# A change to a kernel

A Trainium2 kernel in raw Bass. Each change is traced through the code before it is run; then its result is given, and at the end why.

## The inputs

From the reference program:

~~~python
kernel_name = 'mk_seq_postln_d2_jaxref_r8_f2ff04'
~~~

The reference program's inputs, by name, type and shape:

~~~text
L0_attn_x: float32 [2, 1024, 128]
L0_attn_Wq: float32 [128, 128]
L0_attn_bq: float32 [128]
L0_attn_Wk: float32 [128, 128]
L0_attn_bk: float32 [128]
L0_attn_Wv: float32 [128, 1024]
L0_attn_bv: float32 [1024]
L0_attn_gamma: float32 [128]
L0_attn_beta: float32 [128]
L0_ffn_w1_w: float32 [512, 128]
L0_ffn_w1_s: float32 [512]
L0_ffn_w2_w: float32 [512, 128]
L0_ffn_w2_s: float32 [512]
L0_ffn_h1_w: float32 [512, 512]
L0_ffn_h1_s: float32 [512]
L0_ffn_h2_w: float32 [512, 512]
L0_ffn_h2_s: float32 [512]
L0_ffn_w3_w: float32 [128, 512]
L0_ffn_w3_s: float32 [128]
L1_attn_Wq: float32 [128, 128]
L1_attn_Wk: float32 [128, 128]
L1_attn_Wv: float32 [128, 128]
L1_attn_conv_q: float32 [128, 4]
L1_attn_conv_k: float32 [128, 4]
L1_attn_conv_v: float32 [128, 4]
L1_attn_Wb: float32 [128, 4]
L1_attn_fir_short: float32 [4, 32, 3]
L1_attn_fir_long: float32 [4, 32, 31]
L1_attn_Wg: float32 [128, 4]
L1_attn_bg: float32 [4]
L1_attn_Wl: float32 [128, 12]
L1_attn_bl: float32 [12]
L1_attn_log_temp: float32 [4]
L1_attn_rms_w: float32 [32]
L1_attn_Wo: float32 [128, 128]
L1_ffn_k0: bool [256, 512]
L1_ffn_k1: bool [512, 512]
L1_ffn_k2: bool [512, 128]
L1_ffn_s0: float32 []
L1_ffn_s1: float32 []
L1_ffn_s2: float32 []
~~~

## The kernel

This version passes the check below. Parts that the changes do not touch are left out, as marked.

~~~python
import concourse.bass as bass
from concourse import mybir
from contextlib import ExitStack
F32, F32R, BF16, U8 = mybir.dt.float32, mybir.dt.float32r, mybir.dt.bfloat16, mybir.dt.uint8
ALU = mybir.AluOpType
ACT = mybir.ActivationFunctionType
AX = mybir.AxisListType
P = 128
D = 128
B, S = 2, 1024
NT = B * S // P
GT = 512
GROUPS = B * S // GT
# ... lines 14 to 16 left out
SCORE_SCALE = float(DK0) ** -0.5
FH = 512
FB = FH // P
LN_EPS = 1e-5
C = 32
CONV, FIRS, FIRL = 4, 3, 31
class Chain:
    def __init__(self, engine, semaphore, base=0):
        self.engine, self.semaphore, self.base, self.n = engine, semaphore, base, 0
    def __call__(self, instruction):
        self.n += 1
        instruction.then_inc(self.semaphore, 1)
        self.engine.wait_ge(self.semaphore, self.base + self.n)
# ... lines 30 to 41 left out
def program(nc, dr, out_dram, x_dram, q_scratch, k_scratch, ctx):
    def sb(name, shape, dt=F32):
        return ctx.enter_context(nc.sbuf_tensor(name, shape, dt))
    early = ExitStack()
    early_sems = []
    def sem(name):
        early_sems.append(early.enter_context(nc.semaphore(name)))
        return early_sems[-1]
    ps = ctx.enter_context(nc.psum_tensor("ps", [P, 8, 512], F32))
    X = sb("X", [P, NT, D])
    ident, ident_bf = sb("ident", [P, P]), sb("ident_bf", [P, P], BF16)
    neg_half = sb("neg_half", [P, 16])
# ... lines 54 to 60 left out
    bc = prep[:].rearrange("p (b c n e) -> p b c n e", b=B, c=4, n=8)
# ... lines 62 to 69 left out
    def sbw(name, shape, dt=F32):
        return ffn_weights.enter_context(nc.sbuf_tensor(name, shape, dt))
# ... lines 72 to 79 left out
    sub = ExitStack()
    def sb(name, shape, dt=F32):
# ... lines 82 to 105 left out
    one, bv_all = sb("one", [1, P]), sb("bv_all", [P, P])
# ... lines 107 to 113 left out
        stats_ready, rstd_ready, xn_ready = sem("stats_ready"), sem("rstd_ready"), sem("xn_ready")
# ... lines 115 to 124 left out
        dve_step, pool_step = sem("dve_step1"), sem("pool_step1")
# ... lines 126 to 304 left out
            def rstd(g):
                pool.wait_ge(stats_ready, g + 1)
                nc.gpsimd.tensor_tensor(rs[:, g, :], rs[:, g, :], neg_half[:, 0:4], ALU.pow).then_inc(rstd_ready, 1)
# ... lines 308 to 402 left out
            def normalise(g):
                dve.wait_ge(rstd_ready, g + 1)
                if g >= 2:
                    dve.wait_ge(xnT_psum, g - 1)
                for n in range(4):
                    last = nc.vector.tensor_scalar(xn[:, g % 2, n, :], X[:, 4 * g + n, :], mv[:, g, n, 0:1],
                                                   rs[:, g, n:n + 1], ALU.subtract, ALU.mult)
                last.then_inc(xn_ready, 1)
# ... lines 411 to 476 left out
            def transposes(g):
                pe.wait_ge(xn_ready, g + 1)
                if g >= 2:
                    pe.wait_ge(xnT_ready, g)
                for n in range(4):
                    last = nc.tensor.transpose(ps[:, T_BANK[g], P * n:P * n + P], xn[:, g % 2, n, :], ident[:])
                last.then_inc(xnT_psum, 1)
# ... lines 484 to 592 left out
    sub = ExitStack()
    def sb3(name, shape, dt=F32):
        return sub.enter_context(nc.sbuf_tensor(name, shape, dt))
    xt_hi, xt_lo = sb3("xt_hi", [P, GT], F32R), sb3("xt_lo", [P, GT], F32R)
    hf = sb3("hf", [P, FB, GT])
    h_hi, h_lo = sb3("h_hi", [P, 3, FB, GT], F32R), sb3("h_lo", [P, 3, FB, GT], F32R)
    y_feat = sb3("y_feat", [P, GT])
    mv2, st62, rs2 = sb3("mv2", [P, GROUPS, 4, 2]), sb3("st62", [P, GROUPS, 4, 6]), sb3("rs2", [P, GROUPS, 4])
    with nc.Block() as block:
        stats_ready, rstd_ready, x1_ready = sem("ln1_stats"), sem("ln1_rstd"), sem("x1_ready")
        stats2_ready, rstd2_ready, x2_ready = sem("ln2_stats"), sem("ln2_rstd"), sem("x2_ready")
        xT_psum, xT_hi, xT_lo = sem("x1T_psum"), sem("x1T_hi"), sem("x1T_lo")
        gate_psum, up_psum = sem("gate_psum"), sem("up_psum")
        silu_done, h_ready = sem("silu_done"), sem("h_ready")
        hid_psum = sem("hid_psum")
        hi_ready, lo_ready = sem("h_hi_ready"), sem("h_lo_ready")
        y_psum, y_scaled, yT_psum, y_added = sem("y_psum"), sem("y_scaled"), sem("yT_psum"), sem("y_added")
        dve_step, pool_step = sem("dve_step3"), sem("pool_step3")
        @block.scalar
        def _(act):
            def transposed(g):
                act.wait_ge(xT_psum, g + 1)
                nc.scalar.copy(xt_hi[:], ps[:, 1, :]).then_inc(xT_hi, 1)
# ... lines 616 to 625 left out
            def gelu(g, layer, o):
                act.wait_ge(hid_psum, 8 * g + 4 * (layer - 1) + o + 1)
                act.wait_ge(lo_ready, 12 * g + 4 * (layer - 1) + o + 1)
                bank, scale = ps[:, 4 * (layer - 1) + o, :], ffn_scale[:, 1 + layer, o:o + 1]
# ... lines 630 to 649 left out
        def _(pool):
            link = Chain(pool, pool_step)
            def rstd(g, stats, rstd_sem, mvt, rst):
                pool.wait_ge(stats, g + 1)
                link(nc.gpsimd.tensor_scalar(rst[:, g, :], mvt[:, g, :, 1], LN_EPS, None, ALU.add))
                nc.gpsimd.tensor_tensor(rst[:, g, :], rst[:, g, :], neg_half[:, 0:4], ALU.pow).then_inc(rstd_sem, 1)
            for g in range(GROUPS):
                rstd(g, stats_ready, rstd_ready, mv, rs)
            for g in range(GROUPS):
                rstd(g, stats2_ready, rstd2_ready, mv2, rs2)
        @block.vector
        def _(dve):
            link = Chain(dve, dve_step)
            def stats(g, ready, st, mvt):
                for n in range(4):
                    last = nc.vector.bn_stats(st[:, g, n, :], X[:, 4 * g + n, :])
                link(last)
                for n in range(4):
                    last = nc.vector.bn_aggr(mvt[:, g, n, :], st[:, g, n, :])
                last.then_inc(ready, 1)
            def normalise(g, rstd, ready, mvt, rst):
                dve.wait_ge(rstd, g + 1)
                for n in range(4):
                    tile = X[:, 4 * g + n, :]
                    last = nc.vector.tensor_scalar(tile, tile, mvt[:, g, n, 0:1], rst[:, g, n:n + 1], ALU.subtract, ALU.mult)
                last.then_inc(ready, 1)
            def transposed(g):
                dve.wait_ge(xT_hi, g + 1)
                nc.vector.tensor_tensor(xt_lo[:], ps[:, 1, :], xt_hi[:].bitcast(F32), ALU.subtract).then_inc(xT_lo, 1)
            def gated(g, o):
# ... lines 680 to 686 left out
            def add_y(g):
                dve.wait_ge(yT_psum, g + 1)
                x4 = X[:, 4 * g:4 * g + 4, :].rearrange("p n d -> p (n d)")
                nc.vector.tensor_tensor(x4, x4, ps[:, 6, :], ALU.add).then_inc(y_added, 1)
# ... lines 691 to 729 left out
        def _(pe):
# ... lines 731 to 737 left out
            def transposes(g):
                pe.wait_ge(x1_ready, g + 1)
                for n in range(4):
                    last = nc.tensor.transpose(ps[:, 1, P * n:P * n + P], X[:, 4 * g + n, :], ident[:])
                last.then_inc(xT_psum, 1)
# ... lines 743 to 753 left out
            def hidden(g, layer, w0):
# ... lines 755 to 785 left out
    with nc.Block() as block:
        @block.gpsimd
        def _(pool):
            for s in early_sems[0::4]:
                pool.sem_clear(s)
        @block.sync
        def _(sp):
            for s in early_sems[1::4]:
                sp.sem_clear(s)
        @block.scalar
        def _(act):
            for s in early_sems[2::4]:
                act.sem_clear(s)
        @block.vector
        def _(dve):
            for s in early_sems[3::4]:
                dve.sem_clear(s)
    early.close()
    def sem(name):
        return ctx.enter_context(nc.semaphore(name))
    sub = ExitStack()
    def sb4(name, shape, dt=F32):
        return sub.enter_context(nc.sbuf_tensor(name, shape, dt))
    def sem4(name, n=1):
        made = [ctx.enter_context(nc.semaphore(f"{name}{i}")) for i in range(n)]
        return made if n > 1 else made[0]
    def sb_kept(name, shape, dt=F32):
        return ctx.enter_context(nc.sbuf_tensor(name, shape, dt))
# ... lines 814 to 824 stand in the diff
    keep_local = sb4("keep_local", [P, NT, 4])
    xf = sb4("xf", [P, GT])
    x_hi, x_lo = sb4("x_hi4", [P, B, XCOLS], F32R), sb4("x_lo4", [P, B, XCOLS], F32R)
    mt = sb4("mt", [P, B, 4, 8, C])
    kq = sb4("kq", [P, 2, B * S])
    ks, qs = kq[:, 0, :], kq[:, 1, :]
    vpad = sb4("vpad", [P, B, S + FIRL - 1])
    sq = sb4("sq", [P, 2, GT])
    rn = xn[:].rearrange("p a n d -> p a (n d)")
    vtok = sb4("vtok", [P, NT, P])
# ... lines 835 to 843 stand in the diff
    blend = low[:].rearrange("p h (a n) e -> p (h a) (n e)", a=1)
    oss, ors = sb4("oss", [P, GROUPS, 16]), sb4("ors", [P, GROUPS, 16])
    osq, oT = (vk[:, 8 * i:8 * i + 4].rearrange("p n h a e -> p (n h a e)").rearrange("p (i t) -> p i t", i=2) for i in range(2))
    mv3, st63, rs3 = mv, st6, rs
# ... lines 848 to 854 left out
    def v_rows(g):
        return vpad[:, g // 2, FIRL - 1 + GT * (g % 2):FIRL - 1 + GT * (g % 2) + GT]
    def heads(ap):
        return ap.rearrange("p (n h e) -> p n h e", h=4, e=C)
# ... lines 859 to 864 stand in the diff
        diag_ready, wo_scaled = sem4("diag_ready"), sem4("wo_scaled")
        xT_psum, xf_ready, xhi_ready, xlo_ready = sem4("x2T_psum"), sem4("xf_ready"), sem4("xhi_ready"), sem4("xlo_ready")
        conv_psum, silu_done = sem4("conv_psum"), sem4("silu_done4")
        gates_psum, gates_biased, gates_exp, beta_ready, mix_done = (sem4("gates_psum"), sem4("gates_biased"), sem4("gates_exp"),
                                                                     sem4("beta_ready"), sem4("mix_done"))
        sq_ready, ss_psum, ln_done, rn_ready, normed = (sem4("sq_ready"), sem4("ss_psum"), sem4("ln_done"), sem4("rn_ready"),
                                                        sem4("qk_normed"))
        vtok_psum, vtok_ready, ktok_psum, ktok_ready, vb_ready, kb_ready = (
            sem4("vtok_psum"), sem4("vtok_ready"), sem4("ktok_psum"), sem4("ktok_ready"), sem4("vb_ready", 2), sem4("kb_ready", 2))
        tri_psum, att_psum, tri_masked, att_ready, low_ready = (sem4("tri_psum"), sem4("att_psum"), sem4("tri_masked"),
                                                                sem4("att_ready"), sem4("low_ready", 2))
        low_stored, low_in, inv_ready, inv_stored, inv_in = (sem4("low_stored", 2), sem4("low_in", 2), sem4("inv_ready", 2),
                                                             sem4("inv_stored", 2), sem4("inv_in", 2))
        fir_psum, fir_copied, fir_tok_psum, fir_tok_ready = sem4("fir_psum"), sem4("fir_copied"), sem4("fir_tok_psum"), sem4("fir_tok_ready")
        weighted = sem4("weighted")
        uw_psum, uw_ready, mg_psum, m_ready, g_ready, b_psum, b_ready = (
            sem4("uw_psum"), sem4("uw_ready"), sem4("mg_psum"), sem4("m_ready"), sem4("g_ready"), sem4("b_psum"), sem4("b_ready"))
        state_psum, state_ready, o_begun, o_psum = sem4("state_psum"), sem4("state_ready"), sem4("o_begun"), sem4("o_psum")
        local_ready = sem4("local_ready")
        blended, osq_ready, oss_ready, ors_ready, o_scaled = (sem4("blended"), sem4("osq_ready"), sem4("oss_ready"), sem4("ors_ready"),
                                                              sem4("o_scaled"))
# ... lines 886 to 891 stand in the diff
            sp.dma_start(fir_l[:], dr["L1_attn_fir_long"].rearrange("h c k -> (h c) k")).then_inc(rest_in, 16)
            sp.dma_start(wo1[:], dr["L1_attn_Wo"]).then_inc(rest_in, 16)
# ... lines 894 to 896 left out
            sp.dma_start(k1[:], dr["L1_ffn_k1"].rearrange("(a p) n -> p a n", p=P)).then_inc(signs_in, 16)
            sp.dma_start(k2[:], dr["L1_ffn_k2"].rearrange("(a p) n -> p a n", p=P)).then_inc(signs_in, 16)
# ... lines 899 to 906 left out
            for b in range(B):
                sp.wait_ge(inv_ready[b], 1)
# ... lines 909 to 914 stand in the diff
                n, m = j + 1, C - 1 - j
                part = prod[:, b, 0:n, 0:m]
                link(engine.tensor_tensor(part, lp[:, b, j + 1:C, j:j + 1].rearrange("p i o -> p o i").broadcast_to([P, n, m]),
                                          tp[:, b, 0:n, j:j + 1].broadcast_to([P, n, m]), ALU.mult))
# ... lines 919 to 926 left out
        def times_beta(engine, eng, g):
            for i, ready, done in ((0, vtok_ready, vb_ready), (1, ktok_ready, kb_ready)):
                eng.wait_ge(ready, g + 1)
                for n in range(4):
                    t = 4 * g + n
                    src = vtok[:, t, :].rearrange("p (h e) -> p h e", h=4) if i == 0 else ka[:, t, :, 0, :]
# ... lines 933 to 943 left out
        def _(dve):
# ... lines 945 to 955 left out
            def normalise(g, i):
                dve.wait_ge(rn_ready, 2 * g + i + 1)
                t = rows((ks, qs)[i], g)
                nc.vector.tensor_tensor(t, t, rn[:, i, :], ALU.mult).then_inc(normed, 1)
# ... lines 960 to 1020 left out
            def transitions(b):
                view = "p (n a e) -> p n a e"
                dve.wait_ge(mg_psum, b + 1)
                for c in range(4):
                    src = ps[:, c, :].rearrange(view, n=8, a=2)
# ... lines 1026 to 1028 left out
                for c in range(4):
                    src = ps[:, c, :].rearrange(view, n=8, a=2)
# ... lines 1031 to 1044 left out
            weigh(1)
            transitions(0)
# ... lines 1047 to 1067 stand in the diff
                g = FINAL[i]
                dve.wait_ge(osq_ready, i + 1)
                nc.vector.tensor_reduce(oss[:, g, :], osq[:, i % 2, :].rearrange("p (a e) -> p a e", e=C), AX.X, ALU.add).then_inc(oss_ready, 1)
            def scale_o(i):
                g = FINAL[i]
# ... lines 1073 to 1112 stand in the diff
            link(nc.gpsimd.memset(xf[:, 0:2 * (CONV - 1)], 0.0))
            for b in range(B):
                link(nc.gpsimd.tensor_copy(x_hi[:, b, 0:CONV - 1], xf[:, 0:CONV - 1]))
                link(nc.gpsimd.tensor_copy(x_lo[:, b, 0:CONV - 1], xf[:, 0:CONV - 1]))
# ... lines 1117 to 1123 left out
            nc.gpsimd.tensor_tensor(fir_diag[:, FIRL:TAPS, :], eye.broadcast_to([P, FIRS, C]),
                                    fir_s[:].rearrange("p (t o) -> p t o", o=1).broadcast_to([P, FIRS, C]), ALU.mult).then_inc(diag_ready, 1)
            nc.gpsimd.tensor_scalar(wo1[:], wo1[:], rmsw[:, 0:1], None, ALU.mult).then_inc(wo_scaled, 1)
# ... lines 1127 to 1132 left out
            link(nc.gpsimd.tensor_scalar(s_sign[:, 0:2], s_in[:, 0:2], 0.0, 2.0, ALU.is_ge, ALU.mult))
            link(nc.gpsimd.tensor_scalar(s_sign[:, 0:2], s_sign[:, 0:2], -1.0, None, ALU.add))
            link(nc.gpsimd.tensor_tensor(s_out[:, 0:2], s_in[:, 0:2], s_sign[:, 0:2], ALU.mult))
# ... lines 1136 to 1141 stand in the diff
                                               vtok[:, 4 * g:4 * g + 4, :].rearrange("p n (h e) -> p n h e", h=4),
                                               per_head(mixw[:, 4 * g:4 * g + 4, 0:12:3]), ALU.mult)
            link(last)
            for i, g in enumerate(FINAL):
                v4 = vtok[:, 4 * g:4 * g + 4, :].rearrange("p n (h e) -> p n h e", e=C)
# ... lines 1147 to 1159 stand in the diff
            act.wait_ge(padded, 1)
            def load_x(g):
                act.wait_ge(xT_psum, g + 1)
                if g >= 1:
                    act.wait_ge(gates_psum, g)
                nc.scalar.copy(xf[:], ps[:, 0, :]).then_inc(xf_ready, 1)
                cols = slice(CONV - 1 + GT * (g % 2), CONV - 1 + GT * (g % 2) + GT)
                nc.scalar.copy(x_hi[:, g // 2, cols], ps[:, 0, :]).then_inc(xhi_ready, 1)
            def norms(g, i):
# ... lines 1169 to 1173 left out
                nc.scalar.activation(rn[:, i, :], rn[:, i, :], ACT.Exp, scale=-0.5).then_inc(rn_ready, 1)
            def vtok_copy(g):
                act.wait_ge(vtok_psum, g + 1)
                nc.scalar.copy(vtok[:, 4 * g:4 * g + 4, :].rearrange("p n d -> p (n d)"), ps[:, 0, :]).then_inc(vtok_ready, 1)
# ... lines 1178 to 1204 left out
            for k in range(2):
                for h in range(4):
                    act.wait_ge(fir_tok_psum, 4 * k + h + 1)
                    nc.scalar.copy(filtered[:, k, h, :], ps[:, 4 * k + h, :]).then_inc(fir_tok_ready, 1)
            for b in range(B):
# ... lines 1210 to 1216 left out
                last.then_inc(b_ready, 1)
            def squares(i):
                act.wait_ge(blended, i + 1)
                if i >= 2:
                    act.wait_ge(oss_ready, i - 1)
                nc.scalar.activation(osq[:, i % 2, :], blend[:, FINAL[i], :], ACT.Square).then_inc(osq_ready, 1)
            def norms_of_o(i):
                g = FINAL[i]
                act.wait_ge(oss_ready, i + 1)
# ... lines 1226 to 1243 stand in the diff
                if g >= 3:
                    pe.wait_ge(ktok_ready, g - 2)
                for n in range(4):
                    last = nc.tensor.transpose(ps[:, 0, P * n:P * n + P], X[:, 4 * g + n, :], ident[:])
                last.then_inc(xT_psum, 1)
# ... lines 1249 to 1356 left out
            def per_chunk(cols, lhs, rhs, place):
                for n in range(8):
                    for i in range(16):
                            c, h = i % 4, (i + i // 4) % 4
                            r = slice(32 * c, 32 * c + 32)
                            bank, o = place(n, c)
# ... lines 1363 to 1377 stand in the diff
                pe.wait_ge(inv_in[b], 16)
                pe.wait_ge(vb_ready[b], 2)
# ... lines 1380 to 1393 left out
                pe.wait_ge(b_ready, b + 1)
# ... lines 1395 to 1397 left out
            pe.wait_ge(o_begun, B)
            def outputs(n, i):
                for b in range(B):
                    for h in range(4):
                        f, c = slice(32 * h, 32 * h + 32), (h + i) % 4
                        last = nc.tensor.matmul(o_region(b, n, c, h), qs[f, chunk(8 * b + n, c)], state[f, 4 * n + c, b, :], start=False,
                                                stop=True, skip_group_check=True)
                return last
# ... lines 1406 to 1412 stand in the diff
                    for h in range(4):
                        f = slice(32 * h, 32 * h + 32)
# ... lines 1415 to 1601 stand in the diff
    from concourse import mybir as _mybir
    from concourse.bass_utils import run_bass_kernel_spmd as _run
# ... lines 1604 to 1621 left out
~~~

## The check

Each version is built for the chip and then run in the instruction-level simulator with its race detector on. The run must end, and the outputs must be finite and agree with the reference within bounds. A version can fail by a data race, a semaphore race, a deadlock, NaN or inf, wrong values, a read of memory that it has not written, or a refusal by the build. The simulator fills memory that was never written with NaN and refuses most reads of bytes that still belong to an earlier tile.

## Change 1, to the kernel above

~~~diff
--- before.py
+++ after.py
@@ -814,11 +814,15 @@
     k0, k1, k2 = sb_kept("k0", [P, 2, FH], U8), sb_kept("k1", [P, FB, FH], U8), sb_kept("k2", [P, FB, D], U8)
     sw0 = sb_kept("sw0", [P, FH], F32R)
     s_in, s_out, s_sign = sb_kept("s_in", [P, 3]), sb_kept("s_out", [P, 3]), sb_kept("s_sign", [P, 2])
+    s_twice = sb_kept("s_twice", [P, 1])
     XCOLS = S + CONV - 1
     TAPS = FIRL + FIRS
+    STEPS = 31
+    inv_flat = sb4("inv_flat", [P, B, 3, C * C])
+    tT = sb4("tT", [P, B, C, C])
+    fir_diag = sb4("fir_diag", [P, TAPS, C])
     wo1 = sb4("wo1", [P, P])
     fir_s, fir_l = sb4("fir_s", [P, FIRS]), sb4("fir_l", [P, FIRL])
-    fir_diag = sb4("fir_diag", [P, TAPS, C])
     rmsw = sb4("rmsw", [P, 1])
     gates, mixw = sb4("gates", [P, NT, 8]), sb4("mixw", [P, NT, 12])
     gmax, gsum = sb4("gmax", [P, NT, 4]), sb4("gsum", [P, NT, 4])
@@ -835,9 +839,7 @@
     ka = sb4("ka", [P, NT, 4, 2, C])
     vk = sb4("vk", [P, NT, 4, 2, C])
     low = sb4("low", [P, 4, NT, C])
-    inv_flat = sb4("inv_flat", [P, B, 3, C * C])
     lp, tp, prod = (inv_flat[:, :, i].rearrange("p b (i e) -> p b i e", i=C) for i in range(3))
-    tT = sb4("tT", [P, B, C, C])
     state = sb4("state", [P, 33, B, C])
     filtered = sb4("filtered", [P, 2, 4, GT])
     filtered_tok = filtered[:].rearrange("p k h (n g e) -> p k g n h e", n=4, g=4)
@@ -859,6 +861,18 @@
     def per_head(ap):
         return ap.rearrange("p n (h o) -> p n h o", o=1).broadcast_to([P, ap.shape[1], 4, C])
     FINAL = (0, 2, 1, 3)
+    sub.close()
+    last_stage = ExitStack()
+    def sb5(name, shape, dt=F32):
+        return last_stage.enter_context(nc.sbuf_tensor(name, shape, dt))
+    h_hi, h_lo = sb5("h_hi5", [P, 2, FB, GT], F32R), sb5("h_lo5", [P, 2, FB, GT], F32R)
+    y_feat = sb5("y_feat5", [P, GT])
+    mv4, st64, rs4 = sb5("mv4", [P, GROUPS, 4, 2]), sb5("st64", [P, GROUPS, 4, 6]), sb5("rs4", [P, GROUPS, 4])
+    x_hi_flat, x_lo_flat = x_hi[:].rearrange("p b c -> p (b c)"), x_lo[:].rearrange("p b c -> p (b c)")
+    sw1 = x_hi_flat[:, 0:FB * FH].rearrange("p (k n) -> p k n", k=FB)
+    sw2 = x_lo_flat[:, 0:FB * D].rearrange("p (k n) -> p k n", k=FB)
+    xt_hi, xt_lo = x_lo_flat[:, GT:2 * GT], x_lo_flat[:, 2 * GT:3 * GT]
+    OT_BANK, Y4_BANK, X3T_BANK = 2, 3, (2, 1, 1, 1)
     with nc.Block() as block:
         rest_in, signs_in = sem4("rest_in"), sem4("signs_in")
         padded, temp_exp = sem4("padded"), sem4("temp_exp")
@@ -886,6 +900,12 @@
         oT_psum, oT_ready, y_psum, stats_ready, rstd_ready, x3_ready = (
             sem4("oT_psum"), sem4("oT_ready"), sem4("y4_psum"), sem4("ln3_stats"), sem4("ln3_rstd"), sem4("x3_ready"))
         dve_step, pool_step = sem4("dve_step4"), sem4("pool_step4")
+        gated, y4_added = sem4("o_gated"), sem4("y4_added")
+        signs_ready = sem4("signs_ready")
+        x3T_psum, x3T_hi, x3T_lo = sem4("x3T_psum"), sem4("x3T_hi"), sem4("x3T_lo")
+        hid_psum, hi_ready, lo_ready = sem4("hid5_psum", 2), sem4("h5_hi_ready"), sem4("h5_lo_ready")
+        y5_psum, y5_scaled, y5T_psum, y5_added = sem4("y5_psum"), sem4("y5_scaled"), sem4("y5T_psum"), sem4("y5_added")
+        stats5_ready, rstd5_ready, out_ready, stored = sem4("ln4_stats"), sem4("ln4_rstd"), sem4("out_ready"), sem4("stored")
         @block.sync
         def _(sp):
             sp.dma_start(fir_s[:], dr["L1_attn_fir_short"].rearrange("h c k -> (h c) k")).then_inc(rest_in, 16)
@@ -909,6 +929,11 @@
                 sp.dma_start(inv_dram[b].rearrange("h n c e i -> (h n c) e i"), tp[:, b]).then_inc(inv_stored[b], 16)
                 sp.wait_ge(inv_stored[b], 16)
                 sp.dma_start(tT[:, b], inv_dram[b].rearrange("h n c e i -> (c e) (h n) i")).then_inc(inv_in[b], 16)
+            out_tiles = out_dram.rearrange("(n p) d -> p n d", p=P)
+            for i, g in enumerate(FINAL):
+                sp.wait_ge(out_ready, i + 1)
+                sp.dma_start(out_tiles[:, 4 * g:4 * g + 4, :], X[:, 4 * g:4 * g + 4, :]).then_inc(stored, 16)
+            sp.wait_ge(stored, 16 * GROUPS)
         def invert(engine, eng, link, b):
             eng.wait_ge(low_in[b], 16)
             for j in range(C - 1):
@@ -1047,21 +1072,17 @@
             weigh(2)
             weigh(3)
             transitions(1)
-            dve.wait_ge(b_ready, B)
-            for j in range(32):
-                added = bc[:, :, j % 4, j // 4, :]
-                if j == 0:
-                    nc.vector.tensor_copy(state[:, 1], added).then_inc(state_ready, 1)
-                else:
-                    dve.wait_ge(state_psum, j)
-                    nc.vector.tensor_tensor(state[:, j + 1], ps[:, j % 2, 0:B * C].rearrange("p (b e) -> p b e", b=B), added,
-                                            ALU.add).then_inc(state_ready, 1)
             def blend_global(i):
                 g = FINAL[i]
-                dve.wait_ge(o_psum, 1)
-                nc.vector.tensor_tensor(heads(blend[:, g, :]), ps[:, 4:8, P * g:P * g + P].rearrange("p h (n e) -> p n h e", e=C), per_head(gates[:, 4 * g:4 * g + 4, 4:8]), ALU.mult).then_inc(dve_step, 1)
-                link.n += 1
-                dve.wait_ge(dve_step, link.n)
+                dve.wait_ge(o_psum, i // 2 + 1)
+                for a in range(2):
+                    src = ps[:, 4 + 2 * (i // 2):6 + 2 * (i // 2), 256 * a + P * (i % 2):256 * a + P * (i % 2) + P]
+                    last = nc.vector.tensor_tensor(heads(blend[:, g, :])[:, :, 2 * a:2 * a + 2, :], src.rearrange("p k (n e) -> p n k e", e=C),
+                                                   per_head(gates[:, 4 * g:4 * g + 4, 4:8])[:, :, 2 * a:2 * a + 2, :], ALU.mult)
+                last.then_inc(gated, 1)
+            def blend_local(i):
+                g = FINAL[i]
+                dve.wait_ge(gated, i + 1)
                 dve.wait_ge(local_ready, i + 1)
                 nc.vector.tensor_tensor(blend[:, g, :], blend[:, g, :], vtok[:, 4 * g:4 * g + 4, :].rearrange("p n d -> p (n d)"), ALU.add).then_inc(blended, 1)
             def sum_squares(i):
@@ -1073,40 +1094,117 @@
                 dve.wait_ge(ors_ready, i + 1)
                 b3 = blend[:, g, :].rearrange("p (a e) -> p a e", e=C)
                 nc.vector.tensor_tensor(b3, b3, ors[:, g, :].rearrange("p (a o) -> p a o", o=1).broadcast_to([P, 16, C]), ALU.mult).then_inc(o_scaled, 1)
-            def residual(i):
+            def add_y4(i):
                 g = FINAL[i]
                 dve.wait_ge(y_psum, i + 1)
                 x4 = X[:, 4 * g:4 * g + 4, :].rearrange("p n d -> p (n d)")
-                link(nc.vector.tensor_tensor(x4, x4, ps[:, i % 2, :], ALU.add))
-                for n in range(4):
-                    last = nc.vector.bn_stats(st63[:, g, n, :], X[:, 4 * g + n, :])
+                nc.vector.tensor_tensor(x4, x4, ps[:, Y4_BANK, :], ALU.add).then_inc(y4_added, 1)
+            def statistics(i, added, st, mvt, ready):
+                g = FINAL[i]
+                dve.wait_ge(added, i + 1)
+                for n in range(4):
+                    last = nc.vector.bn_stats(st[:, g, n, :], X[:, 4 * g + n, :])
                 link(last)
                 for n in range(4):
-                    last = nc.vector.bn_aggr(mv3[:, g, n, :], st63[:, g, n, :])
-                last.then_inc(stats_ready, 1)
-            def last_norm(i):
+                    last = nc.vector.bn_aggr(mvt[:, g, n, :], st[:, g, n, :])
+                last.then_inc(ready, 1)
+            def normalise_rows(i, rstd, mvt, rst, ready):
                 g = FINAL[i]
-                dve.wait_ge(rstd_ready, i + 1)
+                dve.wait_ge(rstd, i + 1)
                 for n in range(4):
                     tile = X[:, 4 * g + n, :]
-                    last = nc.vector.tensor_scalar(tile, tile, mv3[:, g, n, 0:1], rs3[:, g, n:n + 1], ALU.subtract, ALU.mult)
-                last.then_inc(x3_ready, 1)
-            blend_global(0)
-            blend_global(1)
-            sum_squares(0)
-            for i in range(GROUPS):
-                if i + 2 < GROUPS:
-                    blend_global(i + 2)
+                    last = nc.vector.tensor_scalar(tile, tile, mvt[:, g, n, 0:1], rst[:, g, n:n + 1], ALU.subtract, ALU.mult)
+                last.then_inc(ready, 1)
+            def stats3(i):
+                statistics(i, y4_added, st63, mv3, stats_ready)
+            def norm3(i):
+                normalise_rows(i, rstd_ready, mv3, rs3, x3_ready)
+            def transposed(i):
+                dve.wait_ge(x3T_hi, i + 1)
+                nc.vector.scalar_tensor_tensor(xt_lo, ps[:, X3T_BANK[i], :], s_sign[:, 0:1], xt_hi.bitcast(F32), ALU.mult, ALU.subtract).then_inc(x3T_lo, 1)
+            def rests(i, layer, blocks):
+                for o in blocks:
+                    dve.wait_ge(hi_ready, 8 * i + 4 * layer + o + 1)
+                    nc.vector.scalar_tensor_tensor(h_lo[:, layer, o, :], ps[:, 4 * layer + o, :], 0.0, h_hi[:, layer, o, :].bitcast(F32),
+                                                   ALU.max, ALU.subtract).then_inc(lo_ready, 1)
+            def add_y5(i):
+                g = FINAL[i]
+                dve.wait_ge(y5T_psum, i + 1)
+                x4 = X[:, 4 * g:4 * g + 4, :].rearrange("p n d -> p (n d)")
+                nc.vector.tensor_tensor(x4, x4, ps[:, 6, :], ALU.add).then_inc(y5_added, 1)
+            def stats5(i):
+                statistics(i, y5_added, st64, mv4, stats5_ready)
+            def norm5(i):
+                normalise_rows(i, rstd5_ready, mv4, rs4, out_ready)
+            dve.wait_ge(b_ready, B)
+            for j in range(STEPS):
+                added = bc[:, :, j % 4, j // 4, :]
+                if j == 0:
+                    nc.vector.tensor_copy(state[:, 1], added).then_inc(state_ready, 1)
+                else:
+                    dve.wait_ge(state_psum, j)
+                    nc.vector.tensor_tensor(state[:, j + 1], ps[:, j % 2, 0:B * C].rearrange("p (b e) -> p b e", b=B), added,
+                                            ALU.add).then_inc(state_ready, 1)
+                if j == 20:
+                    blend_global(0)
+                if j == 21:
+                    blend_local(0)
+                if j == 22:
+                    blend_global(1)
+                if j == 23:
+                    sum_squares(0)
+                if j == 24:
+                    blend_local(1)
+                if j == 25:
+                    scale_o(0)
+                if j == 26:
+                    sum_squares(1)
+                if j == 28:
+                    scale_o(1)
+            add_y4(0)
+            stats3(0)
+            blend_global(2)
+            blend_global(3)
+            norm3(0)
+            add_y4(1)
+            stats3(1)
+            transposed(0)
+            rests(0, 0, range(FB))
+            norm3(1)
+            blend_local(2)
+            rests(0, 1, (0,))
+            sum_squares(2)
+            rests(0, 1, (1,))
+            transposed(1)
+            scale_o(2)
+            blend_local(3)
+            rests(0, 1, (2,))
+            sum_squares(3)
+            rests(0, 1, (3,))
+            scale_o(3)
+            add_y4(2)
+            rests(1, 0, range(FB))
+            stats3(2)
+            for i in range(1, GROUPS):
+                add_y5(i - 1)
+                if i == 1:
+                    norm3(2)
+                rests(i, 1, (0, 1))
                 if i + 1 < GROUPS:
-                    sum_squares(i + 1)
-                scale_o(i)
-                if i >= 1:
-                    residual(i - 1)
-                if i >= 2:
-                    last_norm(i - 2)
-            residual(GROUPS - 1)
-            last_norm(GROUPS - 2)
-            last_norm(GROUPS - 1)
+                    transposed(i + 1)
+                rests(i, 1, (2, 3))
+                if i == 1:
+                    add_y4(3)
+                    stats3(3)
+                stats5(i - 1)
+                if i + 1 < GROUPS:
+                    rests(i + 1, 0, range(FB))
+                if i == 1:
+                    norm3(3)
+                norm5(i - 1)
+            add_y5(GROUPS - 1)
+            stats5(GROUPS - 1)
+            norm5(GROUPS - 1)
         @block.gpsimd
         def _(pool):
             link = Chain(pool, pool_step)
@@ -1136,6 +1234,12 @@
             link(nc.gpsimd.tensor_scalar(s_out[:, 2:3], s_in[:, 2:3], 8.0, None, ALU.mult))
             link(nc.gpsimd.tensor_tensor(s_out[:, 2:3], s_out[:, 2:3], s_out[:, 0:1], ALU.mult))
             link(nc.gpsimd.tensor_tensor(s_out[:, 2:3], s_out[:, 2:3], s_out[:, 1:2], ALU.mult))
+            link(nc.gpsimd.tensor_scalar(s_twice[:], s_sign[:, 1:2], 2.0, None, ALU.mult))
+            pool.wait_ge(conv_psum, 3 * GROUPS)
+            for k in range(FB):
+                last = nc.gpsimd.tensor_scalar(sw1[:, k, :], k1[:, k, :], s_twice[:, 0:1], s_sign[:, 1:2], ALU.mult, ALU.subtract)
+            last.then_inc(signs_ready, 1)
+            nc.gpsimd.tensor_scalar(sw2, k2[:], 2.0, -1.0, ALU.mult, ALU.add).then_inc(signs_ready, 1)
             pool.wait_ge(mix_done, 1)
             for g in FINAL:
                 last = nc.gpsimd.tensor_tensor(vtok[:, 4 * g:4 * g + 4, :].rearrange("p n (h e) -> p n h e", h=4),
@@ -1147,13 +1251,16 @@
                 pool.wait_ge(weighted, i + 1)
                 link(nc.gpsimd.tensor_tensor(v4, v4, filtered_tok[:, 0, g], ALU.add))
                 nc.gpsimd.tensor_tensor(v4, v4, filtered_tok[:, 1, g], ALU.add).then_inc(local_ready, 1)
-            def rstd(i):
+            def rstd(i, stats, mvt, rst, ready):
                 g = FINAL[i]
-                pool.wait_ge(stats_ready, i + 1)
-                link(nc.gpsimd.tensor_scalar(rs3[:, g, :], mv3[:, g, :, 1], LN_EPS, None, ALU.add))
-                nc.gpsimd.tensor_tensor(rs3[:, g, :], rs3[:, g, :], neg_half[:, 0:4], ALU.pow).then_inc(rstd_ready, 1)
+                pool.wait_ge(stats, i + 1)
+                link(nc.gpsimd.tensor_scalar(rst[:, g, :], mvt[:, g, :, 1], LN_EPS, None, ALU.add))
+                nc.gpsimd.tensor_tensor(rst[:, g, :], rst[:, g, :], neg_half[:, 0:4], ALU.pow).then_inc(ready, 1)
+            for i in range(3):
+                rstd(i, stats_ready, mv3, rs3, rstd_ready)
+            rstd(3, stats_ready, mv3, rs3, rstd_ready)
             for i in range(GROUPS):
-                rstd(i)
+                rstd(i, stats5_ready, mv4, rs4, rstd5_ready)
         @block.scalar
         def _(act):
             nc.scalar.activation(temp[:], temp[:], ACT.Exp, scale=-1.0).then_inc(temp_exp, 1)
@@ -1226,18 +1333,53 @@
                 nc.scalar.activation(ors[:, g, :], oss[:, g, :], ACT.Ln, scale=1.0 / C, bias=eps_rms[:, 0:1]).then_inc(ln_done, 1)
                 act.wait_ge(ln_done, 2 * GROUPS + i + 1)
                 nc.scalar.activation(ors[:, g, :], ors[:, g, :], ACT.Exp, scale=-0.5).then_inc(ors_ready, 1)
-            squares(0)
-            squares(1)
-            norms_of_o(0)
-            for i in range(GROUPS):
-                if i + 1 < GROUPS:
-                    norms_of_o(i + 1)
+            def load_oT(i):
                 act.wait_ge(oT_psum, i + 1)
                 if i >= 2:
                     act.wait_ge(y_psum, i - 1)
-                nc.scalar.copy(oT[:, i % 2, :], ps[:, 2 + i % 2, :]).then_inc(oT_ready, 1)
-                if i + 2 < GROUPS:
-                    squares(i + 2)
+                nc.scalar.copy(oT[:, i % 2, :], ps[:, OT_BANK, :]).then_inc(oT_ready, 1)
+            def transposed(i):
+                act.wait_ge(x3T_psum, i + 1)
+                nc.scalar.activation(xt_hi, ps[:, X3T_BANK[i], :], ACT.Copy, scale=s_sign[:, 0:1]).then_inc(x3T_hi, 1)
+            def relus(i, layer, blocks):
+                for o in blocks:
+                    act.wait_ge(hid_psum[layer], 4 * i + o + 1)
+                    nc.scalar.activation(h_hi[:, layer, o, :], ps[:, 4 * layer + o, :], ACT.Relu).then_inc(hi_ready, 1)
+            def scale_y5(i):
+                act.wait_ge(y5_psum, i + 1)
+                if i >= 1:
+                    act.wait_ge(y5T_psum, i)
+                nc.scalar.activation(y_feat[:], ps[:, 7, :], ACT.Copy, scale=s_out[:, 2:3]).then_inc(y5_scaled, 1)
+            squares(0)
+            norms_of_o(0)
+            squares(1)
+            norms_of_o(1)
+            load_oT(0)
+            load_oT(1)
+            transposed(0)
+            relus(0, 0, range(FB))
+            squares(2)
+            relus(0, 1, (0,))
+            norms_of_o(2)
+            relus(0, 1, (1,))
+            transposed(1)
+            squares(3)
+            relus(0, 1, (2,))
+            load_oT(2)
+            norms_of_o(3)
+            relus(0, 1, (3,))
+            relus(1, 0, range(FB))
+            scale_y5(0)
+            for i in range(1, GROUPS):
+                relus(i, 1, (0, 1))
+                if i == 1:
+                    load_oT(3)
+                if i + 1 < GROUPS:
+                    transposed(i + 1)
+                relus(i, 1, (2, 3))
+                if i + 1 < GROUPS:
+                    relus(i + 1, 0, range(FB))
+                scale_y5(i)
         @block.tensor
         def _(pe):
             def transposes(g):
@@ -1363,15 +1505,15 @@
                             last = nc.tensor.matmul(ps[32 * h:32 * h + 32, bank, o:o + cols], lhs(r, n, h), rhs(r, n, h), start=True, stop=True)
                 return last
             def o_region(b, n, c, h):
-                t = 8 * b + n
-                return ps[32 * c:32 * c + 32, 4 + h, C * t:C * t + C]
+                o = 256 * (h // 2) + P * b + C * (n % 4)
+                return ps[32 * c:32 * c + 32, 4 + 2 * (n // 4) + h % 2, o:o + C]
             def begin_outputs(b):
                 for n in range(8):
                     for h in range(4):
                         for c in range(4):
                             r = slice(32 * c, 32 * c + 32)
                             last = nc.tensor.matmul(o_region(b, n, c, h), ka[r, 8 * b + n, h, 1, :], uw(b, r, n, h)[:, 0:32],
-                                                    start=(b == 0 and n == 0), stop=False, skip_group_check=True)
+                                                    start=(b == 0 and n % 4 == 0 and h < 2), stop=False, skip_group_check=True)
                 last.then_inc(o_begun, 1)
             pe.wait_ge(fir_tok_ready, 8)
             for b in range(B):
@@ -1406,7 +1548,25 @@
             pe.wait_ge(g_ready, B)
             pe.wait_ge(m_ready, B)
             pe.wait_ge(b_ready, B)
-            for j in range(1, 32):
+            def o_to_features(i, tiles):
+                g = FINAL[i]
+                pe.wait_ge(o_scaled, i + 1)
+                if i >= 1:
+                    pe.wait_ge(oT_ready, i)
+                for n in tiles:
+                    last = nc.tensor.transpose(ps[:, OT_BANK, P * n:P * n + P], blend[:, g, P * n:P * n + P], ident[:])
+                if tiles[-1] == 3:
+                    last.then_inc(oT_psum, 1)
+            def project(i, tiles):
+                pe.wait_ge(oT_ready, i + 1)
+                if i >= 1:
+                    pe.wait_ge(y4_added, i)
+                for n in tiles:
+                    last = nc.tensor.matmul(ps[:, Y4_BANK, P * n:P * n + P], oT[:, i % 2, P * n:P * n + P], wo1[:], start=True, stop=True)
+                if tiles[-1] == 3:
+                    last.then_inc(y_psum, 1)
+            pe.wait_ge(wo_scaled, 1)
+            for j in range(1, STEPS):
                 n, c = j // 4, j % 4
                 pe.wait_ge(state_ready, j)
                 for b in range(B):
@@ -1415,187 +1575,86 @@
                         last = nc.tensor.matmul(ps[f, j % 2, C * b:C * b + C], mt[f, b, c, n, :], state[f, j, b, :], start=True, stop=True)
                 last.then_inc(state_psum, 1)
                 if n >= 1:
-                    outputs(n - 1, c)
+                    last = outputs(n - 1, c)
+                if j == 19:
+                    last.then_inc(o_psum, 1)
+                if j == 27:
+                    o_to_features(0, (0, 1))
+                if j == 28:
+                    o_to_features(0, (2, 3))
+                if j == 30:
+                    project(0, (0, 1))
+            pe.wait_ge(state_ready, STEPS)
+            outputs(6, 3)
+            project(0, (2, 3))
             for i in range(4):
                 last = outputs(7, i)
             last.then_inc(o_psum, 1)
-            pe.wait_ge(wo_scaled, 1)
-            def project(i):
+            o_to_features(1, (0, 1, 2, 3))
+            def x3_transposes(i):
                 g = FINAL[i]
-                pe.wait_ge(oT_ready, i + 1)
-                if i >= 2:
-                    pe.wait_ge(stats_ready, i - 1)
-                else:
-                    pe.wait_ge(state_ready, 32)
-                for n in range(4):
-                    last = nc.tensor.matmul(ps[:, i % 2, P * n:P * n + P], oT[:, i % 2, P * n:P * n + P], wo1[:], start=True, stop=True)
-                last.then_inc(y_psum, 1)
-            for i in range(GROUPS):
-                g = FINAL[i]
-                pe.wait_ge(o_scaled, i + 1)
-                if i >= 2:
-                    pe.wait_ge(oT_ready, i - 1)
-                for n in range(4):
-                    last = nc.tensor.transpose(ps[:, 2 + i % 2, P * n:P * n + P], blend[:, g, P * n:P * n + P], ident[:])
-                last.then_inc(oT_psum, 1)
-                if i >= 1:
-                    project(i - 1)
-            project(GROUPS - 1)
-    sub.close()
-    sub = ExitStack()
-    def sb5(name, shape, dt=F32):
-        return sub.enter_context(nc.sbuf_tensor(name, shape, dt))
-    sw1, sw2 = sb5("sw1", [P, FB, FH], F32R), sb5("sw2", [P, FB, D], F32R)
-    xt_hi, xt_lo = sb5("xt_hi5", [P, GT], F32R), sb5("xt_lo5", [P, GT], F32R)
-    y_feat, s_twice = sb5("y_feat5", [P, GT]), sb5("s_twice", [P, 1])
-    h_hi, h_lo = sb5("h_hi5", [P, 2, FB, GT], F32R), sb5("h_lo5", [P, 2, FB, GT], F32R)
-    mv4, st64, rs4 = sb5("mv4", [P, GROUPS, 4, 2]), sb5("st64", [P, GROUPS, 4, 6]), sb5("rs4", [P, GROUPS, 4])
-    with nc.Block() as block:
-        signs_ready = sem("signs_ready")
-        xT_psum, xT_hi, xT_lo = sem("x3T_psum"), sem("x3T_hi"), sem("x3T_lo")
-        hid_psum = [sem(f"hid5_psum{i}") for i in range(2)]
-        hi_ready, lo_ready = sem("h5_hi_ready"), sem("h5_lo_ready")
-        y_psum, y_scaled, yT_psum, y_added = sem("y5_psum"), sem("y5_scaled"), sem("y5T_psum"), sem("y5_added")
-        stats_ready, rstd_ready, out_ready, stored = sem("ln4_stats"), sem("ln4_rstd"), sem("out_ready"), sem("stored")
-        dve_step, pool_step = sem("dve_step5"), sem("pool_step5")
-        @block.sync
-        def _(sp):
-            out_tiles = out_dram.rearrange("(n p) d -> p n d", p=P)
-            for g in range(GROUPS):
-                sp.wait_ge(out_ready, g + 1)
-                sp.dma_start(out_tiles[:, 4 * g:4 * g + 4, :], X[:, 4 * g:4 * g + 4, :]).then_inc(stored, 16)
-            sp.wait_ge(stored, 16 * GROUPS)
-        @block.scalar
-        def _(act):
-            def transposed(g):
-                act.wait_ge(xT_psum, g + 1)
-                nc.scalar.activation(xt_hi[:], ps[:, 1, :], ACT.Copy, scale=s_sign[:, 0:1]).then_inc(xT_hi, 1)
-            def relus(g, layer, blocks):
-                for o in blocks:
-                    act.wait_ge(hid_psum[layer], 4 * g + o + 1)
-                    nc.scalar.activation(h_hi[:, layer, o, :], ps[:, 4 * layer + o, :], ACT.Relu).then_inc(hi_ready, 1)
-            transposed(0)
-            relus(0, 0, range(FB))
-            for g in range(GROUPS):
-                relus(g, 1, (0, 1))
-                if g + 1 < GROUPS:
-                    transposed(g + 1)
-                relus(g, 1, (2, 3))
-                if g + 1 < GROUPS:
-                    relus(g + 1, 0, range(FB))
-                act.wait_ge(y_psum, g + 1)
-                if g >= 1:
-                    act.wait_ge(yT_psum, g)
-                nc.scalar.activation(y_feat[:], ps[:, 7, :], ACT.Copy, scale=s_out[:, 2:3]).then_inc(y_scaled, 1)
-        @block.gpsimd
-        def _(pool):
-            link = Chain(pool, pool_step)
-            def rstd(g):
-                pool.wait_ge(stats_ready, g + 1)
-                link(nc.gpsimd.tensor_scalar(rs4[:, g, :], mv4[:, g, :, 1], LN_EPS, None, ALU.add))
-                nc.gpsimd.tensor_tensor(rs4[:, g, :], rs4[:, g, :], neg_half[:, 0:4], ALU.pow).then_inc(rstd_ready, 1)
-            link(nc.gpsimd.tensor_scalar(s_twice[:], s_sign[:, 1:2], 2.0, None, ALU.mult))
-            nc.gpsimd.tensor_scalar(sw1[:], k1[:], s_twice[:, 0:1], s_sign[:, 1:2], ALU.mult, ALU.subtract).then_inc(signs_ready, 1)
-            nc.gpsimd.tensor_scalar(sw2[:], k2[:], 2.0, -1.0, ALU.mult, ALU.add).then_inc(signs_ready, 1)
-            for g in range(GROUPS):
-                rstd(g)
-        @block.vector
-        def _(dve):
-            link = Chain(dve, dve_step)
-            def transposed(g):
-                dve.wait_ge(xT_hi, g + 1)
-                nc.vector.scalar_tensor_tensor(xt_lo[:], ps[:, 1, :], s_sign[:, 0:1], xt_hi[:].bitcast(F32), ALU.mult, ALU.subtract).then_inc(xT_lo, 1)
-            def normalise(g):
-                dve.wait_ge(rstd_ready, g + 1)
-                for n in range(4):
-                    tile = X[:, 4 * g + n, :]
-                    last = nc.vector.tensor_scalar(tile, tile, mv4[:, g, n, 0:1], rs4[:, g, n:n + 1], ALU.subtract, ALU.mult)
-                last.then_inc(out_ready, 1)
-            def rests(g, layer, blocks):
-                for o in blocks:
-                    dve.wait_ge(hi_ready, 8 * g + 4 * layer + o + 1)
-                    nc.vector.scalar_tensor_tensor(h_lo[:, layer, o, :], ps[:, 4 * layer + o, :], 0.0, h_hi[:, layer, o, :].bitcast(F32),
-                                                   ALU.max, ALU.subtract).then_inc(lo_ready, 1)
-            def add_y(g):
-                dve.wait_ge(yT_psum, g + 1)
-                x4 = X[:, 4 * g:4 * g + 4, :].rearrange("p n d -> p (n d)")
-                nc.vector.tensor_tensor(x4, x4, ps[:, 6, :], ALU.add).then_inc(y_added, 1)
-            def stats(g):
-                dve.wait_ge(y_added, g + 1)
-                for n in range(4):
-                    last = nc.vector.bn_stats(st64[:, g, n, :], X[:, 4 * g + n, :])
-                link(last)
-                for n in range(4):
-                    last = nc.vector.bn_aggr(mv4[:, g, n, :], st64[:, g, n, :])
-                last.then_inc(stats_ready, 1)
-            transposed(0)
-            rests(0, 0, range(FB))
-            for g in range(GROUPS):
-                if g >= 1:
-                    add_y(g - 1)
-                rests(g, 1, (0, 1))
-                if g + 1 < GROUPS:
-                    transposed(g + 1)
-                rests(g, 1, (2, 3))
-                if g >= 1:
-                    stats(g - 1)
-                if g + 1 < GROUPS:
-                    rests(g + 1, 0, range(FB))
-                if g >= 1:
-                    normalise(g - 1)
-            add_y(GROUPS - 1)
-            stats(GROUPS - 1)
-            normalise(GROUPS - 1)
-        @block.tensor
-        def _(pe):
-            def transposes(g):
-                for n in range(4):
-                    last = nc.tensor.transpose(ps[:, 1, P * n:P * n + P], X[:, 4 * g + n, :], ident[:])
-                last.then_inc(xT_psum, 1)
-            def first(g):
-                pe.wait_ge(xT_hi, g + 1)
-                pe.wait_ge(xT_lo, g + 1)
+                pe.wait_ge(x3_ready, i + 1)
+                if i == 0:
+                    pe.wait_ge(oT_ready, 2)
+                for n in range(4):
+                    last = nc.tensor.transpose(ps[:, X3T_BANK[i], P * n:P * n + P], X[:, 4 * g + n, :], ident[:])
+                last.then_inc(x3T_psum, 1)
+            def first(i):
+                pe.wait_ge(x3T_hi, i + 1)
+                pe.wait_ge(x3T_lo, i + 1)
                 for o in range(FB):
+                    if o == Y4_BANK and i < 3:
+                        pe.wait_ge(y4_added, i + 2)
                     w = sw0[:, P * o:P * o + P]
-                    nc.tensor.matmul(ps[:, o, :], w, xt_lo[:], start=True, stop=False)
-                    nc.tensor.matmul(ps[:, o, :], w, xt_hi[:], start=False, stop=True).then_inc(hid_psum[0], 1)
-            def hidden(g, o):
-                if o == 2 and g >= 1:
-                    pe.wait_ge(y_added, g)
+                    nc.tensor.matmul(ps[:, o, :], w, xt_lo, start=True, stop=False)
+                    nc.tensor.matmul(ps[:, o, :], w, xt_hi, start=False, stop=True).then_inc(hid_psum[0], 1)
+            def hidden(i, o):
+                if o == 2 and i == 0:
+                    pe.wait_ge(gated, GROUPS)
+                if o == 2 and i >= 1:
+                    pe.wait_ge(y5_added, i)
                 for k in range(FB):
                     if o == 0:
-                        pe.wait_ge(lo_ready, 8 * g + k + 1)
+                        pe.wait_ge(lo_ready, 8 * i + k + 1)
                     w = sw1[:, k, P * o:P * o + P]
                     nc.tensor.matmul(ps[:, 4 + o, :], w, h_lo[:, 0, k, :], start=(k == 0), stop=False)
                     last = nc.tensor.matmul(ps[:, 4 + o, :], w, h_hi[:, 0, k, :], start=False, stop=(k == FB - 1))
                 last.then_inc(hid_psum[1], 1)
-            def y_to_tokens(g):
-                pe.wait_ge(y_scaled, g + 1)
+            def y_to_tokens(i):
+                pe.wait_ge(y5_scaled, i + 1)
                 for n in range(4):
                     last = nc.tensor.transpose(ps[:, 6, P * n:P * n + P], y_feat[:, P * n:P * n + P], ident[:])
-                last.then_inc(yT_psum, 1)
-            transposes(0)
+                last.then_inc(y5T_psum, 1)
+            project(1, (0, 1, 2, 3))
+            x3_transposes(0)
             first(0)
-            pe.wait_ge(signs_ready, 1)
-            for g in range(GROUPS):
-                hidden(g, 0)
-                if g >= 1:
-                    y_to_tokens(g - 1)
-                hidden(g, 1)
-                if g + 1 < GROUPS:
-                    transposes(g + 1)
-                hidden(g, 2)
-                hidden(g, 3)
-                if g + 1 < GROUPS:
-                    first(g + 1)
-                pe.wait_ge(signs_ready, 2)
-                pe.wait_ge(lo_ready, 8 * g + 8)
+            pe.wait_ge(signs_ready, 2)
+            for i in range(GROUPS):
+                hidden(i, 0)
+                if i >= 1:
+                    y_to_tokens(i - 1)
+                hidden(i, 1)
+                if i == 1:
+                    o_to_features(3, (0, 1, 2, 3))
+                if i + 1 < GROUPS:
+                    x3_transposes(i + 1)
+                hidden(i, 2)
+                if i == 0:
+                    o_to_features(2, (0, 1, 2, 3))
+                if i == 1:
+                    project(3, (0, 1, 2, 3))
+                hidden(i, 3)
+                if i == 0:
+                    project(2, (0, 1, 2, 3))
+                if i + 1 < GROUPS:
+                    first(i + 1)
+                pe.wait_ge(lo_ready, 8 * i + 8)
                 for k in range(FB):
                     nc.tensor.matmul(ps[:, 7, :], sw2[:, k, :], h_lo[:, 1, k, :], start=(k == 0), stop=False)
                     last = nc.tensor.matmul(ps[:, 7, :], sw2[:, k, :], h_hi[:, 1, k, :], start=False, stop=(k == FB - 1))
-                last.then_inc(y_psum, 1)
+                last.then_inc(y5_psum, 1)
             y_to_tokens(GROUPS - 1)
-    sub.close()
+    last_stage.close()
 def kernel(**inputs):
     import numpy as _np
     import concourse.bacc as _bacc
~~~

### Trace

1. Hunks in order.
- Allocation: `s_twice` is kept. `inv_flat`, `tT` and `fir_diag` move to the head of the `sb4` stack. `STEPS = 31`.
- `sub.close()` now comes before the block. `h_hi`, `h_lo`, `y_feat`, `mv4`, `st64` and `rs4` are allocated from `last_stage`. `sw1`, `sw2`, `xt_hi` and `xt_lo` become views of `x_hi` and `x_lo`. Banks: `OT_BANK`=2, `Y4_BANK`=3, `X3T_BANK`=(2,1,1,1).
- The last block's semaphores join this block. Sync gains the output stores.
- Vector: recurrence of 31 steps with blends interleaved, then both norms and the last FFN.
- Pool: sign weights after `conv_psum`, then both `rstd` series.
- Scalar: oT loads, relus and y scaling interleaved.
- Tensor: new `o_region`, new start flags, interleaved projection and FFN. The old last block is deleted.

2. Do the new buffers overlay only dead bytes? Freed head per partition: `inv_flat` 2·3·1024·4 = 24576, `tT` 8192, `fir_diag` 34·32·4 = 4352, ending at 37120. New: `h_hi` 16384, `h_lo` 16384, `y_feat` 2048, `mv4` 128, `st64` 384, `rs4` 64, ending at 35392. So `h_hi` and `h_lo` fall exactly on `inv_flat` and `tT`, and the rest falls in `fir_diag`. `wo1` starts at 37120, untouched. This assumes the freed space is handed out again from the start; the allocator's lines are not shown.

3. Are the old readers finished? `inv_flat` is read by the store ending in `inv_stored[b]`; `tT` is loaded after it, and `pe.wait_ge(inv_in[b], 16)` precedes the recurrence. The first `h_hi` write is `relus(0, 0, ...)` after `hid_psum[0]`, a much later Tensor increment; `h_lo` follows `hi_ready`. The filter matmuls precede `fir_tok_ready`, so `y_feat` and `mv4` come later too. The Trainium skill's TensorE page says matmuls complete in program order, so one late increment covers earlier Tensor reads.

4. Views of `x_hi`/`x_lo`: each has 2·1027 = 2054 columns. `sw1` takes 0:2048; `sw2` takes 0:512; `xt_hi` 512:1024; `xt_lo` 1024:1536. All fit and are disjoint. Pool waits `conv_psum` to 12 before writing; the convolution lines are left out, but the name and the three projections per group agree with 3·4. `xt_hi` is written after `x3T_psum`, later in Tensor order. Could that wait block Pool for work the convolutions need? `padded`, `diag_ready` and `wo_scaled` come earlier in Pool's stream, and the next Pool step waits `mix_done`; nothing printed closes a cycle.

5. Signs and scales: `s_sign`, `s_out` and `s_twice` are linked. Scalar's `transposed(0)` is reached through Pool `rstd_ready`, `x3_ready`, `x3T_psum`, so they are visible. `sw0` is written in lines not shown. The Tensor engine waits `signs_ready` 2 before `hidden(0, 0)`.

6. Recurrence. Vector j writes `state[:, j+1]`, so j=30 writes index 31. `outputs(7, i)` reads at most 4·7+3 = 31. Tensor j=1..30 increments `state_psum` to 30, the last value Vector awaits. Outputs: j=4 gives (0,0), j=30 gives (6,2), then (6,3) and (7,0..3) follow `state_ready` 31. Complete.

7. Regions. Bank is 4+2(n//4)+h%2, column 256(h//2)+128b+32(n%4). Vector's i has `FINAL` g = 0,2,1,3 = 2b+n//4, so i//2 = n//4 and i%2 = b. Its source is banks 4+2(i//2) and the next, columns 256a+128(i%2), with head 2a+k. This matches.
Start flags: n=0, h=0 and 1 clear banks 4 and 5 in quadrant c; h=2 and 3 find clear bits at columns 256 on and overwrite. n=4 clears banks 6 and 7. b=1 uses other columns with clear bits. No later start hits these banks before the sums end.

8. Early read: `o_psum` 1 at j=19 lands after `outputs(3, 3)`, the last for n<4. Vector reads banks 4 and 5 from j=20; Tensor then writes 6 and 7 with n≥4. No bank is shared. `blend_global(2)` waits 2, after `outputs(7, 3)`.

9. Waits in the recurrence: `blend_local(0)`, `sum_squares(0)` (osq 1), `blend_local(1)`, `scale_o(0)` (ors 1), `sum_squares(1)` (osq 2), `scale_o(1)` (ors 2). Scalar: squares 0, norms 0, squares 1, norms 1; each needs only earlier Vector work. Tensor j=27 waits `o_scaled` 1, made at Vector j=25. `load_oT(0)` needs `oT_psum` 1 from j=28; j=30 needs `oT_ready` 1. No cycle.

10. First tail trip. Project 0 gives `y_psum` 1; `add_y4(0)` gives `y4_added` 1; project 1 waits it before bank 3. `x3_transposes(0)` waits `oT_ready` 2, so bank 2 is free. `first(0)` waits `x3T_lo`, so bank 2 was read by both engines; at bank 3 it waits `y4_added` 2, which Vector gives before `transposed(0)`. Banks 4 and 5: `blend_local(1)` waited `gated` 2 before Vector's first `rests`, and `hidden(0, 0)` waits `lo_ready`. Banks 6 and 7: `gated` 4.

11. Does the interleave deadlock? Vector: `blend_local(2)`, rest 0, `sum_squares(2)`, rest 1, `transposed(1)`, `scale_o(2)`, `blend_local(3)`, rest 2, `sum_squares(3)`, rest 3, `scale_o(3)`. Scalar: squares 2, relu 0, norms 2, relu 1, `transposed(1)`, squares 3, relu 2, `load_oT(2)`, norms 3, relu 3. Tensor: hidden 0, 1, x3T 1, hidden 2, features 2 (`o_scaled` 3), hidden 3, project 2. Each wait meets an earlier item: `squares(3)` needs `blended` 4, whose Vector predecessors need nothing of Scalar after `transposed(1)`. `load_oT(2)` needs features 2, whose `o_scaled` 3 is past. Open ends all resolve.

12. Middle trip i=1. `first(1)` waits `y4_added` 3 at bank 3; Vector's `add_y4(2)` stands before `rests(1, 0, ...)`. Bank 2 was released by `oT_ready` 3 in `project(2)`. Bank 7: `y_to_tokens(0)` waits `y5_scaled` 1 before `hidden(1, 3)`. Bank 6: `hidden(1, 2)` waits `y5_added` 1. Features 3 precede x3T 2; Scalar does `load_oT(3)` then `transposed(2)`, the same order. `add_y4(3)` precedes `rests(2, 0, ...)`, so `first(2)` gets `y4_added` 4. Pool's `rstd` 3 comes before the second series, and `stats3(3)` comes before `stats5(0)`.

13. Last trip: i=3 makes hi counts 29 to 32, `lo_ready` 32, y5, tokens, add, stats and norm. `out_ready` reaches 4 and the stores use the same `FINAL` order. `xt_hi` reuse at i+1 follows `x3T_psum` after `first(i)`.

14. Operand rules: each Vector tail op reads at most one PSUM tensor; Pool touches only SBUF; `per_head` slices keep shape [P,4,2,C]. New semaphores replace the old block's nearly one for one.

15. Forecast: no printed line shows a fault. The riskiest access is writing `h_hi`/`h_lo` over `inv_flat` and `tT`, closed by `pe.wait_ge(inv_in[b], 16)` followed by `hid_psum`. What remains open is in left-out lines: the `conv_psum` count, the `k1` load wait, and the order of `sw0`. A pass is the likelier result.

Verdict before the run: it passes the check (chance of passing: 79 in 100).

### Result

The version failed with a data race.

~~~text
PsumBankConflict: PSUM bank conflict (core 0): PE WRITE(ps) and the earlier PE WRITE(ps) both use PSUM bank 6, partitions 0-31, and nothing orders them: the earlier instruction is PE instruction #4700 and engine PE is only synchronized with PE instructions through #4693. PSUM collision: two Tensor Engine matmuls from different row tiles (stationary operands at SBUF partitions 64 and 0, tiling mode 32x32) write the same PSUM bank quadrant (partitions 0-31 and 0-31) without ordering. The PE array runs different row tiles of one tiling mode concurrently; on trn2 this is NRT error 1004 (PSUM_COLLISION) at 4 or more fp32 columns per matmul and silently wrong sums at 1-2 columns.
Prior Instruction I-9360 :  PE Matmult out=[dt.float32@ps_set+3520:[[4096, 32], [1, 32]]] in=[dt.float32@state_set+136736:[[2112, 32], [1, 32]], dt.float32@kq_set+265984:[[4096, 32], [1, 32]]] start_tensor_calc=False stop_tensor_calc=True tile_size=(32, 32) tile_position=(64, 0) 
Current Instruction I-9377 :  PE Matmult out=[dt.float32@ps_set+3168:[[4096, 32], [1, 32]]] in=[dt.float32@state_set+1792:[[2112, 32], [1, 32]], dt.float32@kq_set+2944:[[4096, 32], [1, 32]]] start_tensor_calc=False stop_tensor_calc=True tile_size=(32, 32) tile_position=(0, 0) 
Prior Instruction Traceback:
  File
~~~

## Trying a fix

The message reports two unordered Tensor writes to bank 6, partitions 0-31. The prior one reads stationary partitions 64 and `ps` offset 3520, so it is head 2 of `outputs(6, 2)`; the current one, partitions 0 and offset 3168, is head 0 of `outputs(7, 0)`. The new `h % 2` in `o_region` puts heads 0 and 2 (and 1 and 3) in one bank, and calls two apart reach one quadrant. In the loop, `state_ready` orders them through the next recurrence matmul. After it, the last wait covers only the j=30 recurrence, through #4693; the eight matmuls of `outputs(6, 2)` follow. The pairs (6,3)/(7,1), (7,0)/(7,2) and (7,1)/(7,3) share the slip. Completion waits or an explicit drain must separate them; separate banks would cost the early read.

~~~diff
--- before.py
+++ after.py
@@ -1586,8 +1586,12 @@
                     project(0, (0, 1))
             pe.wait_ge(state_ready, STEPS)
-            outputs(6, 3)
+            outputs(6, 3).then_inc(state_psum, 1)
             project(0, (2, 3))
             for i in range(4):
+                if i % 2 == 0:
+                    pe.wait_ge(state_psum, STEPS + i // 2)
                 last = outputs(7, i)
+                if i == 1:
+                    last.then_inc(state_psum, 1)
             last.then_inc(o_psum, 1)
             o_to_features(1, (0, 1, 2, 3))
~~~

`state_psum` stands at 30 after the loop. The wait for 31 covers (6,2) and (6,3); the wait for 32 covers (7,0) and (7,1). Vector's last wait, for 30, precedes `state_ready` 31, so the added increments follow it. No semaphore or memory is added. The remaining risk is a fault in the interleaved tail that this stop hid; its printed waits look closed, so a pass is likely. Chance of passing: 82 in 100.

The patched version passed the check.

The run confirms that the two waits on `state_psum` remove the reported conflict and that nothing behind it fails; the patched version was not run on a chip. The patch cures the fault but orders slightly more than needed: `outputs(7, 0)` also waits for `outputs(6, 3)`, and `outputs(7, 2)` for `outputs(7, 1)`, neighbours that share no bank and quadrant. The early read stays.

## Why change 1 failed

The deciding rule is in the message and the Trainium skill's PSUM page: different row tiles must not write one bank and quadrant at once. Before the change `4 + h` gave each head's row tile its own bank, so the tail calls needed no wait. At 32 columns an overlap on a chip raises error 1004; whether this pair overlaps in time was not run.

The trace in hindsight. Step 7 computed the new regions, "4+2(n//4)+h%2", but asked only whether Vector's source and the start flags fit them. Step 8 compared banks between Vector and Tensor alone. No step compared two Tensor writes from different row tiles. Step 6 listed "then (6,3) and (7,0..3) follow `state_ready` 31" and called it complete without asking which earlier outputs that wait covers.

Step 3 cited in-order completion, which is sound for an increment but does not stop row tiles from running concurrently.

The diff showed it in the removed line `return ps[32 * c:32 * c + 32, 4 + h, C * t:C * t + C]`. In the failing version no wait before a call `outputs(7, i)` covers the outputs two calls back. The patched version adds them. Step 15's "no printed line shows a fault" is therefore false, and it ranked the SBUF overlay as riskiest wrongly.

To carry over. When a change repacks matmul outputs so that matmuls from different row tiles of one tiling mode share a PSUM bank and quadrant, list every pair of such writes and find the completion wait or explicit drain between them, especially after the loop whose waits had ordered them.
